# A change to a kernel

A Trainium2 kernel in raw Bass. Each change is traced through the code before it is run; then its result is given, and at the end why.

## The inputs

From the reference program:

~~~python
kernel_name = 'mk_seq_preln_d1_jaxref_r8_66da82'
_drawn_inputs = setup_inputs
def setup_inputs(seed: int=0):
    np.random.seed(seed)
    _w = jnp.asarray
    def _L0_attn_setup():
        import jax, jax.numpy as jnp
        import numpy as np
        key = jax.random.key(seed)
        ks = jax.random.split(key, 6)
        Bsz, S, H, N = (4, 512, 128, 32)
        return {'x': jax.random.normal(ks[0], (Bsz, S, H), jnp.float32), 'A': jax.random.normal(ks[1], (N, N), jnp.float32) * 0.01, 'Bm': jax.random.normal(ks[2], (N, N), jnp.float32) * 0.01, 'C': jax.random.normal(ks[3], (H, N), jnp.float32) * 0.01, 'D': jnp.full((H,), 0.01, jnp.float32), 'W_in': jax.random.normal(ks[4], (N, H), jnp.float32) / np.sqrt(H).astype(np.float32), 'b_in': jnp.zeros((N,), jnp.float32)}
    _L0_attn_in = _L0_attn_setup()
    def _L0_ffn_setup():
        import jax, jax.numpy as jnp
        import numpy as np
        D_MODEL = 128
        NUM_EXPERTS = 8
        HIDDEN = 512
        TOP_K = 2
        key = jax.random.key(seed)
        ks = jax.random.split(key, 6)
        x = jax.random.normal(ks[0], (2, 128, D_MODEL), dtype=jnp.float32)
        gate_w = jax.random.normal(ks[1], (NUM_EXPERTS, D_MODEL), dtype=jnp.float32) * (1.0 / np.sqrt(D_MODEL))
        w1 = jax.random.normal(ks[2], (NUM_EXPERTS, HIDDEN, D_MODEL), dtype=jnp.float32) * (1.0 / np.sqrt(D_MODEL))
        b1 = jax.random.normal(ks[3], (NUM_EXPERTS, HIDDEN), dtype=jnp.float32) * 0.01
        w2 = jax.random.normal(ks[4], (NUM_EXPERTS, D_MODEL, HIDDEN), dtype=jnp.float32) * (1.0 / np.sqrt(HIDDEN))
        b2 = jax.random.normal(ks[5], (NUM_EXPERTS, D_MODEL), dtype=jnp.float32) * 0.01
        return {'x': x, 'gate_w': gate_w, 'w1': w1, 'b1': b1, 'w2': w2, 'b2': b2}
    _L0_ffn_in = _L0_ffn_setup()
    _d = {'L0_attn_x': _L0_attn_in['x'], 'L0_attn_A': _L0_attn_in['A'], 'L0_attn_Bm': _L0_attn_in['Bm'], 'L0_attn_C': _L0_attn_in['C'], 'L0_attn_D': _L0_attn_in['D'], 'L0_attn_W_in': _L0_attn_in['W_in'], 'L0_attn_b_in': _L0_attn_in['b_in'], 'L0_ffn_gate_w': _L0_ffn_in['gate_w'], 'L0_ffn_w1': _L0_ffn_in['w1'], 'L0_ffn_b1': _L0_ffn_in['b1'], 'L0_ffn_w2': _L0_ffn_in['w2'], 'L0_ffn_b2': _L0_ffn_in['b2']}
    _x0 = _d['L0_attn_x']
    _d['L0_attn_x'] = jax.random.normal(jax.random.fold_in(jax.random.key(seed), 1), (16, 256, 128), dtype=_x0.dtype)
    del _x0
    return _d
def setup_inputs(seed=0):
    import zlib
    import numpy as np
    out = dict(_drawn_inputs(seed))
    spreads = {'L0_attn_D': (0.009999999776482582, 0.6), 'L0_attn_b_in': (0.0, 0.8)}
    factors = {'L0_attn_A': 8.0,
     'L0_attn_Bm': 3.528,
     'L0_attn_C': 3.329,
     'L0_attn_W_in': 3.179,
     'L0_ffn_b1': 8.0,
     'L0_ffn_b2': 8.0}
    for name, (base, spread) in spreads.items():
        noise = np.random.default_rng([zlib.crc32(name.encode()), seed]).standard_normal(out[name].shape)
        drawn = base * np.exp(spread * noise) if base else spread * noise
        out[name] = jnp.asarray(drawn.astype(out[name].dtype))
    for name, factor in factors.items():
        out[name] = (out[name] * factor).astype(out[name].dtype)
    return out
~~~

## The kernel

This version passes the check below. Lines that stand in the diff are not repeated here, as marked.

~~~python
import concourse.bass as bass
from concourse import mybir
from contextlib import ExitStack
FP32 = mybir.dt.float32
ALU = mybir.AluOpType
ACT = mybir.ActivationFunctionType
AX = mybir.AxisListType
P = 128
D = 128
N = 32
J = 4
TILES = 8
COLS = TILES * J
SEQ_CHUNKS = 64
SEQS = 2
G = 4
GT = TILES // G
DOUBLINGS = 6
E = 8
# ... lines 20 to 26 stand in the diff
            return ctx.enter_context(nc.sbuf_tensor(name, shape, dt))
        def sem(name):
            return ctx.enter_context(nc.semaphore(name))
        bank = [ctx.enter_context(nc.psum_tensor(f"bank{k}", [P, 512], FP32)) for k in range(8)]
        x_sb = sb("x_sb", [P, TILES, J, D])
        A_sb = sb("A_sb", [N, N])
        AT_sb = sb("AT_sb", [N, N])
        BmT_sb = sb("BmT_sb", [N, N])
        Bm_sb = sb("Bm_sb", [N, N])
        CT_sb = sb("CT_sb", [N, D])
        Win_sb = sb("Win_sb", [N, D])
# ... lines 38 to 50 stand in the diff
        sq = sb("sq", [N, DOUBLINGS, 2, N])
        sqrep = sb("sqrep", [N, DOUBLINGS, G, N])
        bd = sb("bd", [P, DOUBLINGS, P])
        Gst = sb("Gst", [D, (2 * J - 1) * N])
        Msum = sb("Msum", [N, J, N])
        v0 = sb("v0", [N, 1])
        BA = sb("BA", [N, P])
        hbias = sb("hbias", [P, 1])
        bdC = sb("bdC", [P, J, D])
        Rc = sb("Rc", [P, J, D])
        stats = sb("stats", [P, COLS, 6])
        mean = sb("mean", [P, COLS])
        var = sb("var", [P, COLS])
# ... lines 64 to 87 stand in the diff
        s_v = sem("s_v")
        s_a = sem("s_a")
        s_set = sem("s_set")
        s_st = sem("s_st")
        s_var = sem("s_var")
        s_sd = sem("s_sd")
        s_xh = sem("s_xh")
        s_T = sem("s_T")
        s_xhT = sem("s_xhT")
        s_H = sem("s_H")
        s_hloc = sem("s_hloc")
        s_e = sem("s_e")
        s_sc = sem("s_sc")
        s_car = sem("s_car")
        s_y = sem("s_y")
        s_x2 = sem("s_x2")
        s_xd = sem("s_xd")
        s_T2 = sem("s_T2")
        s_xhT2 = sem("s_xhT2")
# ... lines 107 to 152 stand in the diff
                    pool.wait_ge(s_x[h], 16)
# ... lines 154 to 166 stand in the diff
                act.wait_ge(s_var, layer + 1)
                nc.scalar.activation(sd[:, :], var[:, :], ACT.Sqrt).then_inc(s_sd, 1)
            root(0)
            with act.Fori(0, TILES) as i:
                act.wait_ge(s_T, i + 1)
                nc.scalar.activation(xhT[:, i, :, :], bank[0][:, :], ACT.Identity).then_inc(s_xhT, 1)
                act.wait_ge(s_H, i + 1)
                nc.scalar.activation(hloc[:, i, :], bank[1][:, 0:P], ACT.Identity,
                                     bias=hbias[:, :]).then_inc(s_hloc, 1)
            root(1)
            with act.Fori(0, TILES) as i:
# ... lines 178 to 196 stand in the diff
            def link(ins):
                chain[0] += 1
                ins.then_inc(s_v, 1)
                dve.wait_ge(s_v, chain[0])
            nc.vector.memset(Gst[:], 0.0)
            nc.vector.memset(bd[:], 0.0)
            link(nc.vector.memset(ebuf[:], 0.0))
            dve.wait_ge(s_small, 16 * SMALL)
            dve.wait_ge(s_pool, 3)
            nc.vector.tensor_copy(Apow[:, 0, :], ident[0:N, 0:N])
            nc.vector.tensor_copy(ATpow[:, 0, :], ident[0:N, 0:N])
            nc.vector.tensor_copy(Apow[:, 1, :], A_sb[:, :])
            nc.vector.tensor_copy(ATpow[:, 1, :], AT_sb[:, :]).then_inc(s_set, 1)
            S = bank[7]
            dve.wait_ge(s_pe, 1)
            nc.vector.tensor_copy(v0[:, :], bank[5][0:N, 0:1])
            for k in range(2, J + 1):
                dve.wait_ge(s_pe, k)
                nc.vector.tensor_copy(Apow[:, k, :], S[0:N, 0:N])
                nc.vector.tensor_copy(ATpow[:, k, :], S[0:N, N:2 * N]).then_inc(s_set, 1)
            link(nc.vector.tensor_copy(sq[:, 0, :, :].rearrange("n a m -> n (a m)"), S[0:N, 0:2 * N]))
            for k in range(J + 1):
                nc.vector.tensor_copy(ATrep[:, k, :, :], ATpow[:, k, :].unsqueeze(1).to_broadcast([N, G, N]))
            nc.vector.tensor_copy(Msum[:, 0, :], Apow[:, 0, :])
            link(nc.vector.tensor_tensor(Msum[:, 1, :], Apow[:, 0, :], Apow[:, 1, :], ALU.add))
            link(nc.vector.tensor_tensor(Msum[:, 2, :], Msum[:, 1, :], Apow[:, 2, :], ALU.add))
            nc.vector.tensor_tensor(Msum[:, 3, :], Msum[:, 2, :], Apow[:, 3, :], ALU.add).then_inc(s_set, 1)
            for k in range(DOUBLINGS):
                nc.vector.tensor_copy(sqrep[:, k, :, :],
                                      sq[:, k, 1, :].unsqueeze(1).to_broadcast([N, G, N])).then_inc(s_set, 1)
                dve.wait_ge(s_pe, J + 1 + k)
                if k < DOUBLINGS - 1:
                    nc.vector.tensor_copy(sq[:, k + 1, :, :].rearrange("n a m -> n (a m)"), S[0:N, 0:2 * N])
                for g in range(G):
                    last = nc.vector.tensor_copy(bd[N * g:N * g + N, k, N * g:N * g + N],
                                                 S[N * g:N * g + N, 2 * N:3 * N])
                if k < DOUBLINGS - 1:
                    link(last)
                else:
                    last.then_inc(s_set, 1)
            dve.wait_ge(s_pe, J + 1 + DOUBLINGS)
            nc.vector.tensor_copy(BA[:, :], S[0:N, 0:P]).then_inc(s_set, 1)
            dve.wait_ge(s_pe, J + 2 + DOUBLINGS)
            nc.vector.tensor_copy(Gst[:, (J - 1) * N:(2 * J - 1) * N], S[:, 0:J * N])
            nc.vector.tensor_copy(hbias[:, :], S[:, J * N:J * N + 1]).then_inc(s_set, 1)
            dve.wait_ge(s_pe, J + 3 + DOUBLINGS)
            nc.vector.tensor_copy(Rc[:, :, :].rearrange("n j d -> n (j d)"), bank[6][:, :]).then_inc(s_set, 1)
            def statistics(i, src):
                for j in range(J):
                    last = nc.vector.bn_stats(stats[:, bass.ds(J * i + j, 1), :].rearrange("p a s -> p (a s)"),
                                              src[:, i, j, :])
                last.then_inc(s_st, 1)
            def moments(layer):
                dve.wait_ge(s_st, TILES * (layer + 1))
                nc.vector.tensor_tensor(mean[:, :], stats[:, :, 1], stats[:, :, 4], ALU.add)
                nc.vector.tensor_tensor(tn[:, :], stats[:, :, 1], stats[:, :, 4], ALU.subtract)
                link(nc.vector.tensor_tensor(var[:, :], stats[:, :, 2], stats[:, :, 5], ALU.add))
                nc.vector.tensor_scalar(mean[:, :], mean[:, :], 0.5, None, ALU.mult)
                link(nc.vector.tensor_tensor(tn[:, :], tn[:, :], tn[:, :], ALU.mult))
                link(nc.vector.tensor_scalar(tn[:, :], tn[:, :], 0.25, EPS, ALU.mult, ALU.add))
                nc.vector.scalar_tensor_tensor(var[:, :], var[:, :], 1.0 / D, tn[:, :],
                                               ALU.mult, ALU.add).then_inc(s_var, 1)
                dve.wait_ge(s_sd, layer + 1)
                link(nc.vector.reciprocal(rs[:, :], sd[:, :]))
                link(nc.vector.tensor_tensor(tn[:, :], rs[:, :], rs[:, :], ALU.mult))
                link(nc.vector.tensor_tensor(tn[:, :], tn[:, :], var[:, :], ALU.mult))
                link(nc.vector.tensor_scalar(tn[:, :], tn[:, :], -0.5, 1.5, ALU.mult, ALU.add))
# ... lines 264 to 270 stand in the diff
            for h in range(2):
                dve.wait_ge(s_x[h], 16)
            with dve.Fori(0, TILES) as i:
                statistics(i, x_sb)
            moments(0)
            with dve.Fori(0, TILES) as i:
                normalise(i, x_sb)
            dve.wait_ge(s_hloc, TILES)
            for g in range(G):
                last = nc.vector.tensor_copy(
                    ebuf[N * g:N * g + N, :, 1:],
                    hloc[P - N:P, GT * g:GT * g + GT, :].rearrange("n t (s c) -> n (t s) c", s=SEQS))
            last.then_inc(s_e, 1)
            for k in range(DOUBLINGS):
                step = 1 << k
                dve.wait_ge(s_sc, k + 1)
                dve.wait_ge(s_e, k + 1)
                nc.vector.tensor_tensor(
                    ebuf[:, :, 1 + step:], ebuf[:, :, 1 + step:],
                    bank[2][:, 0:GT * P].rearrange("n (s c) -> n s c", c=SEQ_CHUNKS)[:, :, 0:SEQ_CHUNKS - step],
                    ALU.add).then_inc(s_e, 1)
            dve.wait_ge(s_e, DOUBLINGS + 1)
            nc.vector.tensor_copy(cbuf[:, :, :].rearrange("n t (s c) -> n (t s) c", s=SEQS),
                                  ebuf[:, :, 0:SEQ_CHUNKS]).then_inc(s_car, 1)
            dve.wait_ge(s_xd, TILES)
            for i in range(TILES):
                dve.wait_ge(s_y, i + 1)
                x_tile = x_sb[:, i, :, :].rearrange("q j d -> q (j d)")
                nc.vector.tensor_tensor(x_tile, x_tile, bank[i % 2][:, :], ALU.add).then_inc(s_x2, 1)
                dve.wait_ge(s_x2, i + 1)
                statistics(i, x_sb)
# ... lines 302 to 348 stand in the diff
            mm = nc.tensor.matmul
            pe.wait_ge(s_small, 16 * SMALL)
            pe.wait_ge(s_pool, 3)
            pe.wait_ge(s_set, 1)
            mm(bank[5][0:N, 0:1], BmT_sb[:, :], bin_sb[:, :], start=True, stop=True).then_inc(s_pe, 1)
            for k in range(2, J + 1):
                pe.wait_ge(s_set, k - 1)
                mm(S[0:N, 0:N], AT_sb[:, :], Apow[:, k - 1, :], start=True, stop=True)
                mm(S[0:N, N:2 * N], A_sb[:, :], ATpow[:, k - 1, :], start=True, stop=True).then_inc(s_pe, 1)
            for k in range(DOUBLINGS):
                pe.wait_ge(s_set, J + 2 + k)
                mm(S[0:N, 0:N], sq[:, k, 1, :], sq[:, k, 0, :], start=True, stop=True)
                mm(S[0:N, N:2 * N], sq[:, k, 0, :], sq[:, k, 1, :], start=True, stop=True)
                mm(S[:, 2 * N:3 * N], sqrep[:, k, :, :].rearrange("n g m -> n (g m)"), ident[0:N, 0:N],
                   start=True, stop=True).then_inc(s_pe, 1)
            base = J + 1 + DOUBLINGS
            pe.wait_ge(s_set, base + 1)
            mm(S[0:N, 0:P], Bm_sb[:, :], Apow[:, 0:J, :].rearrange("n j m -> n (j m)"),
               start=True, stop=True).then_inc(s_pe, 1)
            pe.wait_ge(s_set, base + 2)
            mm(S[:, 0:P], Win_sb[:, :], BA[:, :], start=True, stop=True)
            mm(S[:, P:P + 1], Msum[:, :, :].rearrange("n j m -> n (j m)"), v0[:, :],
               start=True, stop=True).then_inc(s_pe, 1)
            for j in range(J):
                last = mm(bank[6][:, j * D:j * D + D], ATrep[:, j + 1, :, :].rearrange("n g m -> n (g m)"),
                          CT_sb[:, :], start=True, stop=True)
            last.then_inc(s_pe, 1)
            pe.wait_ge(s_set, base + 4)
# ... lines 377 to 383 stand in the diff
                    last = mm(bank[1][:, 0:P], Gst[:, (J - 1 - j) * N:(2 * J - 1 - j) * N], xhT[:, i, j, :],
                              start=(j == 0), stop=(j == J - 1))
                last.then_inc(s_H, 1)
            for k in range(DOUBLINGS):
                pe.wait_ge(s_e, k + 1)
                mm(bank[2][:, 0:GT * P].rearrange("n (s c) -> n s c", c=SEQ_CHUNKS), bd[:, k, :], ebuf[:, :, 1:],
                   start=True, stop=True).then_inc(s_sc, 1)
            pe.wait_ge(s_car, 1)
            for i in range(TILES):
                g = i // GT
                if i >= 2:
                    pe.wait_ge(s_x2, i - 1)
                mm(bank[i % 2][:, :], hloc[:, i, :], bdC[:, :, :].rearrange("n j d -> n (j d)"),
                   start=True, stop=False)
                mm(bank[i % 2][:, :], cbuf[N * g:N * g + N, i % GT, :],
                   Rc[N * g:N * g + N, :, :].rearrange("n j d -> n (j d)"), start=False, stop=True).then_inc(s_y, 1)
            pe.wait_ge(s_x2, TILES)
# ... lines 401 to 440 stand in the diff
    import concourse.bacc as bacc
    from concourse.bass_utils import run_bass_kernel_spmd
    a = [np.asarray(v) for v in (L0_attn_x, L0_attn_A, L0_attn_Bm, L0_attn_C, L0_attn_D, L0_attn_W_in, L0_attn_b_in,
                                 L0_ffn_gate_w, L0_ffn_w1, L0_ffn_b1, L0_ffn_w2, L0_ffn_b2)]
    x, A, Bm, C, Dv, W_in, b_in, gate_w, w1, b1, w2, b2 = a
# ... lines 446 to 462 stand in the diff
~~~

## The check

Each version is built for the chip and then run in the instruction-level simulator with its race detector on. The run must end, and the outputs must be finite and agree with the reference within bounds. A version can fail by a data race, a semaphore race, a deadlock, NaN or inf, wrong values, a read of memory that it has not written, or a refusal by the build. The simulator fills memory that was never written with NaN and refuses most reads of bytes that still belong to an earlier tile.

## Change 1, to the kernel above

~~~diff
--- before.py
+++ after.py
@@ -20,7 +20,21 @@
 HID = 512
 HC = HID // P
 EPS = 1e-5
-def build(nc, x, A, AT, BmT, Bm, CT, Dv, W_in, b_in, gateT, w1T, b1, w2T, b2, out):
+TOKENS = TILES * J * P
+TOP = 2
+B = 2 * P
+UB = B // P
+NB = (TOP * TOKENS + E * (B - 1)) // B
+NU = NB * UB
+ROW = D + E
+WST = HID + HC * D + HC + 1
+RING = 4
+LOOPED = (NB - RING + 1) // RING * RING
+HALF = TOKENS // 2
+FP16 = mybir.dt.float16
+BF16 = mybir.dt.bfloat16
+I32 = mybir.dt.int32
+def build(nc, x, A, AT, BmT, Bm, CT, Dv, W_in, b_in, gateT, wall, xg, out):
     ctx = ExitStack()
     with ctx:
         def sb(name, shape, dt=FP32):
@@ -38,13 +52,19 @@
         bin_sb = sb("bin_sb", [N, 1])
         Dbc = sb("Dbc", [P, D])
         gateT_sb = sb("gateT_sb", [D, E])
-        w1_sb = sb("w1_sb", [D, E, HID])
-        b1_sb = sb("b1_sb", [P, E * HC])
-        w2_sb = sb("w2_sb", [P, E, HC, D])
-        b2_sb = sb("b2_sb", [D, E])
+        w_sb = sb("w_sb", [P, E, WST])
         ident = sb("ident", [P, P])
-        esel = sb("esel", [E, E, P])
         eiota = sb("eiota", [P, COLS, E])
+        lower = sb("lower", [P, P], BF16)
+        ones = sb("ones", [P, P], BF16)
+        restart = sb("restart", [P, E, COLS])
+        steps = sb("steps", [P, E, TOKENS // B])
+        biota = sb("biota", [1, NB, E])
+        riota = sb("riota", [P, P], FP16)
+        uiota = sb("uiota", [P, NU], FP16)
+        code = sb("code", [P, TOP * COLS])
+        spare = sb("spare", [P, NB, UB])
+        zrow = sb("zrow", [P, ROW])
         Apow = sb("Apow", [N, J + 1, N])
         ATpow = sb("ATpow", [N, J + 1, N])
         ATrep = sb("ATrep", [N, J + 1, G, N])
@@ -64,24 +84,44 @@
         sd = sb("sd", [P, COLS])
         rs = sb("rs", [P, COLS])
         tn = sb("tn", [P, COLS])
-        xh = sb("xh", [P, TILES, J, D])
+        xh = sb("xh", [P, TILES, J, ROW])
         xhT = sb("xhT", [D, TILES, J, P])
         hloc = sb("hloc", [P, TILES, P])
         ebuf = sb("ebuf", [P, GT * SEQS, SEQ_CHUNKS + 1])
         cbuf = sb("cbuf", [P, GT, P])
         lg = sb("lg", [P, COLS, E])
-        comb = sb("comb", [P, COLS, E])
-        tmp = sb("tmp", [P, 4, COLS, E])
+        ex = sb("ex", [P, COLS, E])
+        pr = sb("pr", [P, COLS, E])
+        oh = sb("oh", [P, TOP, COLS, E])
+        both = sb("both", [P, COLS, E], BF16)
         r1 = sb("r1", [P, 6, COLS])
-        combT = sb("combT", [E, TILES, J * P])
-        hsb = sb("hsb", [P, HC, 512])
-        bcs = sb("bcs", [P, 512])
-        tt = sb("tt", [P, 512])
-        acc = sb("acc", [P, 512])
+        tot = sb("tot", [P, E, COLS])
+        upto = sb("upto", [P, E, COLS])
+        cmp_ = sb("cmp_", [P, E, TOKENS // B])
+        nblk = sb("nblk", [P, E])
+        cum = sb("cum", [P, E])
+        first = sb("first", [P, E])
+        bcmp = sb("bcmp", [1, NB, E])
+        bexp = sb("bexp", [1, NB])
+        bexp_i = sb("bexp_i", [1, NB], I32)
+        slot = sb("slot", [P, TOP * COLS])
+        slot_i = sb("slot_i", [P, 3, TOP * COLS], I32)
+        s_in = sb("s_in", [P, 2, TOP * COLS])
+        R = sb("R", [P, TOP * COLS, P], FP16)
+        O = sb("O", [P, TOP * COLS, NU], FP16)
+        dc = sb("dc", [P, 2, NU])
+        idx = sb("idx", [P, NU], I32)
+        ring_i = sb("ring_i", [P, RING * UB], I32)
+        xr = sb("xr", [P, RING, UB, ROW])
+        xgT = sb("xgT", [D, 2, B])
+        wst = sb("wst", [P, 2, WST])
+        hsb = sb("hsb", [P, HC, B])
+        yT = sb("yT", [D, B])
+        ys = sb("ys", [P, 2, UB, D])
         s_small = sem("s_small")
         s_x = [sem(f"s_x{i}") for i in range(2)]
-        s_w1 = sem("s_w1")
-        s_w2 = sem("s_w2")
+        s_w = sem("s_w")
+        s_const = sem("s_const")
         s_id = sem("s_id")
         s_pool = sem("s_pool")
         s_pe = sem("s_pe")
@@ -107,46 +147,85 @@
         s_g = sem("s_g")
         s_exp = sem("s_exp")
         s_lgm = sem("s_lgm")
-        s_cT = sem("s_cT")
-        s_cTs = sem("s_cTs")
+        s_zero = sem("s_zero")
+        s_both = sem("s_both")
+        s_rank = sem("s_rank")
+        s_share = sem("s_share")
+        s_res = sem("s_res")
+        s_rows = sem("s_rows")
+        s_RO = sem("s_RO")
+        s_idx = sem("s_idx")
+        s_be = sem("s_be")
+        s_ring = sem("s_ring")
+        s_gat = [sem(f"s_gat{k}") for k in range(RING)]
+        s_tx = sem("s_tx")
+        s_xgT = sem("s_xgT")
+        s_wst = sem("s_wst")
         s_up = sem("s_up")
         s_h = sem("s_h")
-        s_bc = sem("s_bc")
-        s_bcs = sem("s_bcs")
         s_dn = sem("s_dn")
-        s_free = sem("s_free")
-        s_add = sem("s_add")
-        s_oT = sem("s_oT")
-        s_yo = sem("s_yo")
-        s_out = sem("s_out")
+        s_yT = sem("s_yT")
+        s_ot = sem("s_ot")
+        s_ys = sem("s_ys")
+        s_sca = [sem(f"s_sca{k}") for k in range(2)]
         block = ctx.enter_context(nc.Block())
         x_v = x.rearrange("(i q j) d -> i q (j d)", q=P, j=J)
-        out_v = out.rearrange("(i q j) d -> i q (j d)", q=P, j=J)
-        SMALL = 11 + G
+        out_v = out[0:TOKENS, :].rearrange("(i q j) d -> i q (j d)", q=P, j=J)
+        xg_v = xg[0:TOKENS, :].rearrange("(i q j) w -> i q j w", q=P, j=J)
+        CONSTS = 3 + 6 + 2 * TOP + 2
+        SMALL = 9 + G
+        def scattered(turn, k):
+            return 16 * UB * (turn * (RING // 2) + k // 2 + 2)
         @block.sync
         def _(sp):
             for h in range(2):
                 sp.dma_start(x_sb[:, 4 * h:4 * h + 4, :, :].rearrange("q i j d -> q i (j d)"),
                              x_v[4 * h:4 * h + 4].rearrange("i q n -> q i n")).then_inc(s_x[h], 16)
-            sp.dma_start(w1_sb[:, :, :], w1T).then_inc(s_w1, 16)
-            sp.dma_start(w2_sb[:, :, :, :], w2T).then_inc(s_w2, 16)
+            sp.dma_start(w_sb[:, :, :], wall).then_inc(s_w, 16)
             with sp.Fori(0, TILES) as i:
-                sp.wait_ge(s_yo, i + 1)
+                sp.wait_ge(s_x2, i + 1)
                 sp.dma_start(out_v[bass.ds(i, 1)].rearrange("a q n -> q (a n)"),
-                             x_sb[:, bass.ds(i, 1), :, :].rearrange("q a j d -> q (a j d)")).then_inc(s_out, 16)
-            sp.wait_ge(s_out, 16 * TILES)
+                             x_sb[:, bass.ds(i, 1), :, :].rearrange("q a j d -> q (a j d)")).then_inc(s_res, 16)
+            with sp.Fori(0, TILES) as i:
+                sp.wait_ge(s_xh, TILES + i + 1)
+                sp.dma_start(xg_v[bass.ds(i, 1), :, :, 0:D].rearrange("a q j d -> q (a j) d"),
+                             xh[:, bass.ds(i, 1), :, 0:D].rearrange("q a j d -> q (a j) d")).then_inc(s_rows, 16)
+            sp.wait_ge(s_share, 1)
+            for i in range(TILES):
+                sp.dma_start(xg_v[i, :, :, D:ROW], xh[:, i, :, D:ROW]).then_inc(s_rows, 16)
         @block.gpsimd
         def _(pool):
             nc.gpsimd.memset(ident[:], 0.0).then_inc(s_id, 1)
-            nc.gpsimd.memset(esel[:], 1.0).then_inc(s_id, 1)
             nc.gpsimd.memset(bdC[:], 0.0).then_inc(s_id, 1)
-            pool.wait_ge(s_id, 3)
+            pool.wait_ge(s_id, 2)
             nc.gpsimd.affine_select(out=ident[:], in_=ident[:], compare_op=ALU.not_equal, fill=1.0, base=0,
                                     pattern=[[-1, P]], channel_multiplier=1).then_inc(s_pool, 1)
-            nc.gpsimd.affine_select(out=esel[:], in_=esel[:], compare_op=ALU.is_equal, fill=0.0, base=0,
-                                    pattern=[[-1, E], [0, P]], channel_multiplier=1).then_inc(s_pool, 1)
-            nc.gpsimd.iota(eiota[:], [[0, COLS], [-1, E]], base=E, channel_multiplier=0,
-                           allow_small_or_imprecise_dtypes=True).then_inc(s_pool, 1)
+            nc.gpsimd.memset(zrow[:], 0.0).then_inc(s_zero, 1)
+            pool.wait_ge(s_zero, 1)
+            for u in range(UB):
+                past = TOKENS + P * u
+                nc.gpsimd.dma_start(out[past:past + P, :], zrow[:, 0:D]).then_inc(s_sca[0], 16)
+                nc.gpsimd.dma_start(xg[past:past + P, :], zrow[:, :]).then_inc(s_sca[1], 16)
+            nc.gpsimd.memset(ones[:], 1.0).then_inc(s_const, 1)
+            nc.gpsimd.memset(lower[:], 1.0).then_inc(s_const, 1)
+            nc.gpsimd.memset(restart[:], 1.0).then_inc(s_const, 1)
+            def count(dst, pattern, base=0, q=0):
+                nc.gpsimd.iota(dst, pattern, base=base, channel_multiplier=q,
+                               allow_small_or_imprecise_dtypes=True).then_inc(s_const, 1)
+            count(eiota[:], [[0, COLS], [-1, E]], base=E)
+            count(steps[:], [[0, E], [B, TOKENS // B]])
+            count(biota[:], [[1, NB], [0, E]])
+            count(riota[:], [[1, P]])
+            count(uiota[:], [[1, NU]])
+            for m in range(2 * TOP):
+                count(code[:, m * COLS // 2:(m + 1) * COLS // 2], [[J * P, TILES // 2], [1, J]],
+                      base=1 if m % 2 else -HALF, q=J)
+            count(spare[:], [[0, NB], [P, UB]], base=TOKENS - HALF, q=1)
+            pool.wait_ge(s_const, 3)
+            nc.gpsimd.affine_select(out=lower[:], in_=lower[:], compare_op=ALU.is_gt, fill=0.0, base=0,
+                                    pattern=[[1, P]], channel_multiplier=-1).then_inc(s_const, 1)
+            nc.gpsimd.affine_select(out=restart[:], in_=restart[:], compare_op=ALU.not_equal, fill=0.0, base=0,
+                                    pattern=[[0, E], [1, COLS]], channel_multiplier=0).then_inc(s_const, 1)
             pool.wait_ge(s_small, 16 * SMALL)
             with pool.Fori(0, TILES) as i:
                 for h in range(2):
@@ -154,13 +233,43 @@
                 pool.wait_ge(s_xh, i + 1)
                 nc.gpsimd.tensor_tensor(x_sb[:, i, :, :], x_sb[:, i, :, :],
                                         Dbc[:, :].unsqueeze(1).to_broadcast([P, J, D]), ALU.add).then_inc(s_xd, 1)
+            def gather(turn, k):
+                pool.wait_ge(s_rows, 16 * 2 * TILES)
+                pool.wait_ge(s_ring, RING * turn + k + 1)
+                for u in range(UB):
+                    nc.gpsimd.indirect_dma_start(
+                        out=xr[:, k, u, :], out_offset=None, in_=xg,
+                        in_offset=bass.IndirectOffsetOnAxis(ap=ring_i[:, UB * k + u:UB * k + u + 1], axis=0),
+                    ).then_inc(s_gat[k], 16)
+            def scatter(turn, k):
+                pool.wait_ge(s_ys, RING * turn + k + 1)
+                pool.wait_ge(s_res, 16 * TILES)
+                pool.wait_ge(s_sca[(k + 1) % 2], scattered(turn, k - 1))
+                for u in range(UB):
+                    nc.gpsimd.indirect_dma_start(
+                        out=out, in_=ys[:, k % 2, u, :], in_offset=None, compute_op=ALU.add,
+                        out_offset=bass.IndirectOffsetOnAxis(ap=ring_i[:, UB * k + u:UB * k + u + 1], axis=0),
+                    ).then_inc(s_sca[k % 2], 16)
+            pool.wait_ge(s_sca[1], 16 * UB)
+            for b in range(RING - 1):
+                gather(0, b)
+            with pool.Fori(0, LOOPED // RING) as turn:
+                for k in range(RING):
+                    gather(turn + (k + RING - 1) // RING, (k + RING - 1) % RING)
+                    scatter(turn, k)
+            for b in range(LOOPED, NB):
+                if b + RING - 1 < NB:
+                    gather((b + RING - 1) // RING, (b + RING - 1) % RING)
+                scatter(b // RING, b % RING)
+            for b in (NB - 2, NB - 1):
+                pool.wait_ge(s_sca[b % 2], scattered(b // RING, b % RING))
         @block.scalar
         def _(act):
             for dst, src in ((A_sb, A), (AT_sb, AT), (BmT_sb, BmT), (Bm_sb, Bm), (CT_sb, CT), (Win_sb, W_in),
-                             (bin_sb, b_in), (gateT_sb, gateT), (b1_sb, b1), (b2_sb, b2)):
+                             (bin_sb, b_in), (gateT_sb, gateT)):
                 act.dma_start(dst[:, :], src).then_inc(s_small, 16)
             act.dma_start(Dbc[:, :], Dv.rearrange("(a d) -> a d", a=1).to_broadcast([P, D])).then_inc(s_small, 16)
-            act.wait_ge(s_id, 3)
+            act.wait_ge(s_id, 2)
             for g in range(G):
                 act.dma_start(bdC[N * g:N * g + N, g, :], CT).then_inc(s_small, 16)
             def root(layer):
@@ -178,19 +287,34 @@
                 act.wait_ge(s_T2, i + 1)
                 nc.scalar.activation(xhT[:, i, :, :], bank[0][:, :], ACT.Identity).then_inc(s_xhT2, 1)
             act.wait_ge(s_lgm, 1)
-            nc.scalar.activation(tmp[:, 1, :, :], tmp[:, 0, :, :], ACT.Exp).then_inc(s_exp, 1)
-            with act.Fori(0, TILES) as i:
-                act.wait_ge(s_cT, i + 1)
-                nc.scalar.activation(combT[:, i, :], bank[0][0:E, :], ACT.Identity).then_inc(s_cTs, 1)
-            with act.Fori(0, TILES) as i:
-                for e in range(E):
-                    act.wait_ge(s_bc, E * i + e + 1)
-                    act.wait_ge(s_free, E * i + e + 1)
-                    nc.scalar.activation(bcs[:, :], bank[4][:, :], ACT.Identity).then_inc(s_bcs, 1)
-                    for c in range(HC):
-                        act.wait_ge(s_up, HC * (E * i + e) + c + 1)
-                        nc.scalar.activation(hsb[:, c, :], bank[c][:, :], ACT.Relu,
-                                             bias=b1_sb[:, HC * e + c:HC * e + c + 1]).then_inc(s_h, 1)
+            nc.scalar.activation(ex[:, :, :], lg[:, :, :], ACT.Exp).then_inc(s_exp, 1)
+            def stage(b, k):
+                e = nc.scalar.value_load(bexp_i[0:1, bass.ds(b, 1)], min_val=0, max_val=E - 1)
+                nc.scalar.activation(wst[:, k % 2, :], w_sb[:, bass.ds(e, 1), :].rearrange("p a n -> p (a n)"),
+                                     ACT.Identity).then_inc(s_wst, 1)
+            def hidden(b, k):
+                for c in range(HC):
+                    act.wait_ge(s_up, HC * b + c + 1)
+                    nc.scalar.activation(hsb[:, c, :], bank[c][:, 0:B], ACT.Relu,
+                                         bias=wst[:, k % 2, WST - 1 - HC + c:WST - HC + c]).then_inc(s_h, 1)
+            act.wait_ge(s_w, 16)
+            act.wait_ge(s_be, 1)
+            stage(0, 0)
+            stage(1, 1)
+            act.wait_ge(s_wst, 2)
+            hidden(0, 0)
+            with act.Fori(0, LOOPED // RING) as turn:
+                for k in range(RING):
+                    b = RING * turn + k
+                    hidden(b + 1, k + 1)
+                    stage(b + 2, k)
+                    act.wait_ge(s_wst, b + 3)
+            for b in range(LOOPED, NB):
+                if b + 1 < NB:
+                    hidden(b + 1, b + 1)
+                if b + 2 < NB:
+                    stage(b + 2, b)
+                    act.wait_ge(s_wst, b + 3)
         @block.vector
         def _(dve):
             chain = [0]
@@ -264,7 +388,7 @@
                 link(nc.vector.tensor_tensor(rs[:, :], rs[:, :], tn[:, :], ALU.mult))
             def normalise(i, src):
                 for j in range(J):
-                    last = nc.vector.tensor_scalar(xh[:, i, j, :], src[:, i, j, :],
+                    last = nc.vector.tensor_scalar(xh[:, i, j, 0:D], src[:, i, j, :],
                                                    mean[:, bass.ds(J * i + j, 1)], rs[:, bass.ds(J * i + j, 1)],
                                                    ALU.subtract, ALU.mult)
                 last.then_inc(s_xh, 1)
@@ -302,47 +426,115 @@
             moments(1)
             with dve.Fori(0, TILES) as i:
                 normalise(i, x_sb)
+            dve.wait_ge(s_const, CONSTS)
             dve.wait_ge(s_g, 1)
-            l, ex, pr, oh = tmp[:, 0, :, :], tmp[:, 1, :, :], tmp[:, 2, :, :], tmp[:, 3, :, :]
-            def wide(a):
-                return a.unsqueeze(2).to_broadcast([P, COLS, E])
+            def wide(a, n=E):
+                return a.unsqueeze(2).to_broadcast([P, a.shape[1], n])
             G3 = bank[5][:, 0:COLS * E].rearrange("p (t e) -> p t e", e=E)
-            link(nc.vector.tensor_copy(lg[:, :, :], G3))
-            link(nc.vector.tensor_reduce(r1[:, 0, :], lg[:, :, :], AX.X, ALU.max))
-            nc.vector.tensor_tensor(l, lg[:, :, :], wide(r1[:, 0, :]), ALU.subtract).then_inc(s_lgm, 1)
+            link(nc.vector.tensor_reduce(r1[:, 0, :], G3, AX.X, ALU.max))
+            nc.vector.tensor_tensor(lg[:, :, :], G3, wide(r1[:, 0, :]), ALU.subtract).then_inc(s_lgm, 1)
             dve.wait_ge(s_lgm, 1)
-            link(nc.vector.scalar_tensor_tensor(pr, l, 0.0, eiota[:, :, :], ALU.is_equal, ALU.mult))
-            link(nc.vector.tensor_reduce(r1[:, 1, :], pr, AX.X, ALU.max))
-            link(nc.vector.tensor_tensor(oh, eiota[:, :, :], wide(r1[:, 1, :]), ALU.is_equal))
-            link(nc.vector.scalar_tensor_tensor(pr, oh, -3e38, l, ALU.mult, ALU.add))
-            link(nc.vector.tensor_reduce(r1[:, 2, :], pr, AX.X, ALU.max))
-            link(nc.vector.tensor_tensor(pr, pr, wide(r1[:, 2, :]), ALU.is_equal))
-            link(nc.vector.tensor_tensor(pr, pr, eiota[:, :, :], ALU.mult))
-            link(nc.vector.tensor_reduce(r1[:, 3, :], pr, AX.X, ALU.max))
-            link(nc.vector.tensor_tensor(pr, eiota[:, :, :], wide(r1[:, 3, :]), ALU.is_equal))
-            link(nc.vector.tensor_tensor(oh, oh, pr, ALU.add))
+            link(nc.vector.scalar_tensor_tensor(pr[:, :, :], lg[:, :, :], 0.0, eiota[:, :, :],
+                                                ALU.is_equal, ALU.mult))
+            link(nc.vector.tensor_reduce(r1[:, 1, :], pr[:, :, :], AX.X, ALU.max))
+            link(nc.vector.tensor_tensor(oh[:, 0, :, :], eiota[:, :, :], wide(r1[:, 1, :]), ALU.is_equal))
+            link(nc.vector.scalar_tensor_tensor(pr[:, :, :], oh[:, 0, :, :], -3e38, lg[:, :, :], ALU.mult, ALU.add))
+            link(nc.vector.tensor_reduce(r1[:, 2, :], pr[:, :, :], AX.X, ALU.max))
+            link(nc.vector.tensor_tensor(pr[:, :, :], pr[:, :, :], wide(r1[:, 2, :]), ALU.is_equal))
+            link(nc.vector.tensor_tensor(pr[:, :, :], pr[:, :, :], eiota[:, :, :], ALU.mult))
+            link(nc.vector.tensor_reduce(r1[:, 3, :], pr[:, :, :], AX.X, ALU.max))
+            link(nc.vector.tensor_tensor(oh[:, 1, :, :], eiota[:, :, :], wide(r1[:, 3, :]), ALU.is_equal))
+            nc.vector.tensor_tensor(both[:, :, :], oh[:, 0, :, :], oh[:, 1, :, :], ALU.add).then_inc(s_both, 1)
             dve.wait_ge(s_exp, 1)
-            link(nc.vector.tensor_reduce(r1[:, 4, :], ex, AX.X, ALU.add))
+            link(nc.vector.tensor_reduce(r1[:, 4, :], ex[:, :, :], AX.X, ALU.add))
             link(nc.vector.reciprocal(r1[:, 4, :], r1[:, 4, :]))
-            link(nc.vector.tensor_tensor(pr, ex, wide(r1[:, 4, :]), ALU.mult))
-            link(nc.vector.tensor_tensor(pr, pr, oh, ALU.mult))
-            link(nc.vector.tensor_reduce(r1[:, 4, :], pr, AX.X, ALU.add))
+            dve.wait_ge(s_both, 1)
+            link(nc.vector.tensor_tensor(pr[:, :, :], ex[:, :, :], wide(r1[:, 4, :]), ALU.mult))
+            link(nc.vector.tensor_tensor(pr[:, :, :], pr[:, :, :], both[:, :, :], ALU.mult))
+            link(nc.vector.tensor_reduce(r1[:, 4, :], pr[:, :, :], AX.X, ALU.add))
             link(nc.vector.reciprocal(r1[:, 4, :], r1[:, 4, :]))
-            nc.vector.tensor_tensor(comb[:, :, :], pr, wide(r1[:, 4, :]), ALU.mult).then_inc(s_free, 1)
-            with dve.Fori(0, TILES) as i:
-                for e in range(E):
-                    if e >= 2:
-                        dve.wait_ge(s_add, (E - 1) * i + e - 1)
-                    dve.wait_ge(s_bcs, E * i + e + 1)
-                    dve.wait_ge(s_dn, E * i + e + 1)
-                    nc.vector.scalar_tensor_tensor((tt if e else acc)[:, :], bank[5][:, :], b2_sb[:, e:e + 1],
-                                                   bcs[:, :], ALU.add, ALU.mult).then_inc(s_free, 1)
-                    if e:
-                        dve.wait_ge(s_free, E * i + e + 2)
-                        nc.vector.tensor_tensor(acc[:, :], acc[:, :], tt[:, :], ALU.add).then_inc(s_add, 1)
-                dve.wait_ge(s_oT, i + 1)
-                x_tile = x_sb[:, bass.ds(i, 1), :, :].rearrange("q a j d -> q (a j d)")
-                nc.vector.tensor_tensor(x_tile, x_tile, bank[6][:, :], ALU.add).then_inc(s_yo, 1)
+            nc.vector.tensor_tensor(xh[:, :, :, D:ROW].rearrange("q i j e -> q (i j) e"), pr[:, :, :],
+                                    wide(r1[:, 4, :]), ALU.mult).then_inc(s_share, 1)
+            dve.wait_ge(s_rank, 1)
+            link(nc.vector.tensor_copy(tot[:, :, :], bank[7][:, 0:COLS * E].rearrange("p (t e) -> p e t", e=E)))
+            link(nc.vector.tensor_tensor_scan(upto[:, :, :].rearrange("p e t -> p (e t)"),
+                                              restart[:, :, :].rearrange("p e t -> p (e t)"),
+                                              tot[:, :, :].rearrange("p e t -> p (e t)"), 0.0, ALU.mult, ALU.add))
+            nc.vector.tensor_tensor(tot[:, :, :], upto[:, :, :], tot[:, :, :], ALU.subtract)
+            link(nc.vector.tensor_tensor(cmp_[:, :, :], wide(upto[:, :, COLS - 1], TOKENS // B), steps[:, :, :],
+                                         ALU.is_gt))
+            link(nc.vector.tensor_reduce(nblk[:, :], cmp_[:, :, :], AX.X, ALU.add))
+            link(nc.vector.tensor_tensor_scan(cum[:, :], ones[:, 0:E], nblk[:, :], 0.0, ALU.mult, ALU.add))
+            link(nc.vector.tensor_tensor(first[:, :], cum[:, :], nblk[:, :], ALU.subtract))
+            nc.vector.tensor_tensor(bcmp[:, :, :], biota[:, :, :], cum[0:1, :].unsqueeze(1).to_broadcast([1, NB, E]),
+                                    ALU.is_ge)
+            link(nc.vector.scalar_tensor_tensor(tot[:, :, :], wide(first[:, :], COLS), float(B), tot[:, :, :],
+                                                ALU.mult, ALU.add))
+            link(nc.vector.tensor_reduce(bexp[:, :], bcmp[:, :, :], AX.X, ALU.add))
+            nc.vector.tensor_scalar(bexp_i[:, :], bexp[:, :], float(E - 1), None, ALU.min).then_inc(s_be, 1)
+            link(nc.vector.tensor_tensor(lg[:, :, :], bank[6][:, 0:COLS * E].rearrange("p (t e) -> p t e", e=E),
+                                         tot[:, :, :].rearrange("p e t -> p t e"), ALU.add))
+            for k in range(TOP):
+                link(nc.vector.tensor_tensor(oh[:, k, :, :], oh[:, k, :, :], lg[:, :, :], ALU.mult))
+            link(nc.vector.tensor_reduce(slot[:, :], oh[:, :, :, :].rearrange("p k t e -> p (k t) e"), AX.X, ALU.add))
+            link(nc.vector.tensor_copy(slot_i[:, 0, :], slot[:, :]))
+            nc.vector.tensor_scalar(slot_i[:, 1, :], slot_i[:, 0, :], P - 1, None, ALU.bitwise_and)
+            link(nc.vector.tensor_scalar(slot_i[:, 2, :], slot_i[:, 0, :], P.bit_length() - 1, None,
+                                         ALU.logical_shift_right))
+            link(nc.vector.tensor_copy(s_in[:, :, :], slot_i[:, 1:3, :]))
+            with dve.Fori(0, TOP * COLS // 8) as t:
+                for m in range(8):
+                    n = 8 * t + m
+                    nc.vector.tensor_scalar(R[:, bass.ds(n, 1), :].rearrange("p a r -> p (a r)"), riota[:, :],
+                                            s_in[:, 0, bass.ds(n, 1)], None, ALU.is_equal)
+                    last = nc.vector.tensor_scalar(O[:, bass.ds(n, 1), :].rearrange("p a u -> p (a u)"), uiota[:, :],
+                                                   s_in[:, 1, bass.ds(n, 1)], code[:, bass.ds(n, 1)],
+                                                   ALU.is_equal, ALU.mult)
+                last.then_inc(s_RO, 1)
+            dve.wait_ge(s_idx, 1)
+            a = bank[4][:, 0:NU]
+            nc.vector.scalar_tensor_tensor(dc[:, 1, :], a, 0.0, spare[:, :, :].rearrange("p b u -> p (b u)"),
+                                           ALU.is_equal, ALU.mult)
+            link(nc.vector.tensor_scalar(dc[:, 0, :], a, 0.0, -1.0, ALU.is_gt, ALU.mult))
+            link(nc.vector.scalar_tensor_tensor(dc[:, 0, :], a, float(HALF), dc[:, 0, :], ALU.add, ALU.add))
+            link(nc.vector.tensor_tensor(idx[:, :], dc[:, 0, :], dc[:, 1, :], ALU.add))
+            def ring(b, k):
+                nc.vector.tensor_copy(ring_i[:, UB * k:UB * k + UB], idx[:, bass.ds(UB * b, UB)]).then_inc(s_ring, 1)
+            def rows_in(b, k):
+                dve.wait_ge(s_tx, b + 1)
+                nc.vector.tensor_copy(xgT[:, k % 2, :], bank[6][:, 0:B]).then_inc(s_xgT, 1)
+            def rows_out(turn, k):
+                b = RING * turn + k
+                dve.wait_ge(s_dn, b + 1)
+                nc.vector.tensor_scalar(yT[:, :], bank[4][:, 0:B], wst[:, k % 2, WST - 1:WST], None,
+                                        ALU.add).then_inc(s_yT, 1)
+                e = nc.vector.value_load(bexp_i[0:1, bass.ds(b, 1)], min_val=0, max_val=E - 1)
+                dve.wait_ge(s_ot, b + 1)
+                dve.wait_ge(s_sca[k % 2], scattered(turn, k - 2))
+                for u in range(UB):
+                    last = nc.vector.tensor_scalar(ys[:, k % 2, u, :], bank[5][:, u * P:u * P + P],
+                                                   xr[:, k, u, bass.ds(e + D, 1)], None, ALU.mult)
+                last.then_inc(s_ys, 1)
+            for b in range(RING - 1):
+                ring(b, b)
+            dve.wait_ge(s_wst, 2)
+            rows_in(0, 0)
+            rows_in(1, 1)
+            with dve.Fori(0, LOOPED // RING) as turn:
+                for k in range(RING):
+                    b = RING * turn + k
+                    rows_out(turn, k)
+                    rows_in(b + 2, k)
+                    dve.wait_ge(s_sca[(k + 1) % 2], scattered(turn, k - 1))
+                    ring(b + RING - 1, (k + RING - 1) % RING)
+            for b in range(LOOPED, NB):
+                turn, k = b // RING, b % RING
+                rows_out(turn, k)
+                if b + 2 < NB:
+                    rows_in(b + 2, k)
+                if b + RING - 1 < NB:
+                    dve.wait_ge(s_sca[(k + 1) % 2], scattered(turn, k - 1))
+                    ring(b + RING - 1, (k + RING - 1) % RING)
         @block.tensor
         def _(pe):
             S = bank[7]
@@ -377,7 +569,7 @@
             for i in range(TILES):
                 pe.wait_ge(s_xh, i + 1)
                 for j in range(J):
-                    last = nc.tensor.transpose(bank[0][:, j * P:j * P + P], xh[:, i, j, :], ident[:, :])
+                    last = nc.tensor.transpose(bank[0][:, j * P:j * P + P], xh[:, i, j, 0:D], ident[:, :])
                 last.then_inc(s_T, 1)
                 pe.wait_ge(s_xhT, i + 1)
                 for j in range(J):
@@ -401,40 +593,65 @@
             for i in range(TILES):
                 pe.wait_ge(s_xh, TILES + i + 1)
                 for j in range(J):
-                    last = nc.tensor.transpose(bank[0][:, j * P:j * P + P], xh[:, i, j, :], ident[:, :])
+                    last = nc.tensor.transpose(bank[0][:, j * P:j * P + P], xh[:, i, j, 0:D], ident[:, :])
                 last.then_inc(s_T2, 1)
                 pe.wait_ge(s_xhT2, i + 1)
                 for j in range(J):
                     c = (J * i + j) * E
                     last = mm(bank[5][:, c:c + E], xhT[:, i, j, :], gateT_sb[:, :], start=True, stop=True)
             last.then_inc(s_g, 1)
-            pe.wait_ge(s_free, 1)
-            for i in range(TILES):
-                if i:
-                    pe.wait_ge(s_cTs, i)
-                for j in range(J):
-                    last = nc.tensor.transpose(bank[0][0:E, j * P:j * P + P], comb[:, J * i + j, :], ident[:, :])
-                last.then_inc(s_cT, 1)
-            pe.wait_ge(s_cTs, TILES)
-            pe.wait_ge(s_w1, 16)
-            pe.wait_ge(s_w2, 16)
-            with pe.Fori(0, TILES) as i:
-                for e in range(E):
-                    mm(bank[4][:, :], esel[:, e, :], combT[:, bass.ds(i, 1), :].rearrange("e a n -> e (a n)"),
-                       start=True, stop=True).then_inc(s_bc, 1)
-                    for c in range(HC):
-                        mm(bank[c][:, :], w1_sb[:, e, c * P:c * P + P],
-                           xhT[:, bass.ds(i, 1), :, :].rearrange("d a j q -> d (a j q)"),
-                           start=True, stop=True).then_inc(s_up, 1)
-                    pe.wait_ge(s_free, E * i + e + 1)
-                    for c in range(HC):
-                        pe.wait_ge(s_h, HC * (E * i + e) + c + 1)
-                        last = mm(bank[5][:, :], w2_sb[:, e, c, :], hsb[:, c, :], start=(c == 0), stop=(c == HC - 1))
-                    last.then_inc(s_dn, 1)
-                pe.wait_ge(s_add, (E - 1) * i + E - 1)
-                for j in range(J):
-                    last = nc.tensor.transpose(bank[6][:, j * P:j * P + P], acc[:, j * P:j * P + P], ident[:, :])
-                last.then_inc(s_oT, 1)
+            pe.wait_ge(s_const, CONSTS)
+            pe.wait_ge(s_both, 1)
+            mm(bank[6][:, 0:COLS * E], lower[:, :], both[:, :, :].rearrange("p t e -> p (t e)"), start=True, stop=True)
+            mm(bank[7][:, 0:COLS * E], ones[:, :], both[:, :, :].rearrange("p t e -> p (t e)"),
+               start=True, stop=True).then_inc(s_rank, 1)
+            for n in range(TOP * COLS):
+                if n % 8 == 0:
+                    pe.wait_ge(s_RO, n // 8 + 1)
+                last = mm(bank[4][:, 0:NU], R[:, n, :], O[:, n, :], start=(n == 0), stop=(n == TOP * COLS - 1))
+            last.then_inc(s_idx, 1)
+            def rows_in(turn, k):
+                pe.wait_ge(s_gat[k], 16 * UB * (turn + 1))
+                for u in range(UB):
+                    last = nc.tensor.transpose(bank[6][:, u * P:u * P + P], xr[:, k, u, 0:D], ident[:, :])
+                last.then_inc(s_tx, 1)
+            def up(b, k):
+                pe.wait_ge(s_wst, b + 1)
+                pe.wait_ge(s_xgT, b + 1)
+                for c in range(HC):
+                    mm(bank[c][:, 0:B], wst[:, k % 2, c * P:c * P + P], xgT[:, k % 2, :],
+                       start=True, stop=True).then_inc(s_up, 1)
+            def down(b, k):
+                for c in range(HC):
+                    pe.wait_ge(s_h, HC * b + c + 1)
+                    last = mm(bank[4][:, 0:B], wst[:, k % 2, HID + c * D:HID + c * D + D], hsb[:, c, :],
+                              start=(c == 0), stop=(c == HC - 1))
+                last.then_inc(s_dn, 1)
+            def rows_out(b):
+                pe.wait_ge(s_yT, b + 1)
+                for u in range(UB):
+                    last = nc.tensor.transpose(bank[5][:, u * P:u * P + P], yT[:, u * P:u * P + P], ident[:, :])
+                last.then_inc(s_ot, 1)
+            rows_in(0, 0)
+            pe.wait_ge(s_xgT, 1)
+            rows_in(0, 1)
+            up(0, 0)
+            down(0, 0)
+            with pe.Fori(0, LOOPED // RING) as turn:
+                for k in range(RING):
+                    b = RING * turn + k
+                    up(b + 1, k + 1)
+                    rows_out(b)
+                    rows_in(turn + (k + 2) // RING, (k + 2) % RING)
+                    down(b + 1, k + 1)
+            for b in range(LOOPED, NB):
+                if b + 1 < NB:
+                    up(b + 1, b + 1)
+                rows_out(b)
+                if b + 2 < NB:
+                    rows_in((b + 2) // RING, (b + 2) % RING)
+                if b + 1 < NB:
+                    down(b + 1, b + 1)
 def kernel(L0_attn_x, L0_attn_A, L0_attn_Bm, L0_attn_C, L0_attn_D, L0_attn_W_in, L0_attn_b_in,
            L0_ffn_gate_w, L0_ffn_w1, L0_ffn_b1, L0_ffn_w2, L0_ffn_b2):
     import numpy as np
@@ -446,17 +663,17 @@
     laid = {
         "x": x.reshape(TILES * J * P, D), "A": A, "AT": A.T, "BmT": Bm.T, "Bm": Bm, "CT": C.T, "Dv": Dv,
         "W_in": W_in, "b_in": b_in.reshape(N, 1), "gateT": gate_w.T,
-        "w1T": w1.transpose(2, 0, 1),
-        "b1": b1.reshape(E, HC, P).transpose(2, 0, 1).reshape(P, E * HC),
-        "w2T": w2.transpose(0, 2, 1).reshape(E, HC, P, D).transpose(2, 0, 1, 3),
-        "b2": b2.T,
+        "wall": np.concatenate([w1.transpose(2, 0, 1),
+                                w2.transpose(0, 2, 1).reshape(E, HC, P, D).transpose(2, 0, 1, 3).reshape(P, E, HC * D),
+                                b1.reshape(E, HC, P).transpose(2, 0, 1), b2.T.reshape(D, E, 1)], axis=2),
     }
     laid = {k: np.ascontiguousarray(v) for k, v in laid.items()}
     nc = bacc.Bacc("TRN2", target_bir_lowering=False, num_devices=1)
     args = [nc.dram_tensor(k, v.shape, mybir.dt.float32, kind="ExternalInput").ap() for k, v in laid.items()]
     by = dict(zip(laid, args))
-    out = nc.dram_tensor("out", (TILES * J * P, D), mybir.dt.float32, kind="ExternalOutput").ap()
+    out = nc.dram_tensor("out", (TOKENS + B, D), mybir.dt.float32, kind="ExternalOutput").ap()
+    xg = nc.dram_tensor("xg", (TOKENS + B, ROW), mybir.dt.float32, kind="Internal").ap()
     build(nc, by["x"], by["A"], by["AT"], by["BmT"], by["Bm"], by["CT"], by["Dv"], by["W_in"], by["b_in"],
-          by["gateT"], by["w1T"], by["b1"], by["w2T"], by["b2"], out)
+          by["gateT"], by["wall"], xg, out)
     r = run_bass_kernel_spmd(nc, [laid], core_ids=[0])
-    return r.results[0]["out"].reshape(x.shape)
+    return r.results[0]["out"][0:TOKENS].reshape(x.shape)
~~~

### Trace

1. Hunks in order.
- Constants: TOKENS=4096, B=256, UB=2, NB=10232//256=39, NU=78, ROW=136, WST=1029, RING=4, LOOPED=36, HALF=2048. `build` now takes `wall` and `xg`.
- Buffers: `w_sb` replaces the four weight and bias buffers. `esel`, `comb`, `tmp` and `combT` go. Routing, ring and staging buffers come. `xh` rows widen to 136.
- Semaphores: `s_const`, `s_zero`, `s_both`, `s_rank`, `s_RO`, `s_idx`, `s_be`, `s_ring`, `s_gat[4]`, `s_sca[2]` and others are added. SMALL becomes 9+G.
- Sync: one weight load, residual rows to `out`, rows and shares to `xg`.
- Pool: `esel` memset and select removed, `eiota` moved under `count`, constants added, gather and scatter loops added.
- Scalar: 8 loads in the loop, `s_id` wait 2, `stage` and `hidden`.
- Vector: routing, slots, `R`/`O`, ring and block loops. `normalise` writes 0:D.
- Tensor: transposes read 0:D. Rank, index and block matmuls use banks 0-6 and 7.
- Host: packed weights, `out` of 4352 rows, internal `xg`.

2. Small loads. Scalar issues 8 loads in the tuple loop, 1 for `Dbc` and G=4 for `bdC`, 13 in all, and `SMALL = 9 + G` is 13. The waits at `16 * SMALL` = 208 are met if these DMAs are issued. The four for `bdC` sit behind `act.wait_ge(s_id, 2)`. Pool increments `s_id` at `memset(ident[:], 0.0)` and `memset(bdC[:], 0.0)`, which is 2. Both `s_id` waits were lowered from 3 to match the lost `esel` memset.

3. Constants count. `CONSTS = 3 + 6 + 2 * TOP + 2` = 15. The increments are 3 memsets (ones, lower, restart), 5 counts (eiota, steps, biota, riota, uiota), 4 `code` counts, 1 `spare` count and 2 selects, 15 in all. `pool.wait_ge(s_const, 3)` before the two selects needs the first three increments. They come from earlier instructions of one in-order queue, and the skill page on the GPSIMD engine warns only that the eight cores run apart between instructions. Each completion increment comes after all eight cores, so it covers the memsets it waits for if increments land in issue order. Nothing here stops.

4. Which increments left with the removed Pool lines? Before, `s_pool` was raised three times: by the `ident` select, by the `esel` select and by `iota(eiota...)`. After:
- the `ident` select keeps `.then_inc(s_pool, 1)`;
- the `esel` select is deleted;
- `eiota` is written by `count(eiota[:], [[0, COLS], [-1, E]], base=E)`, and `count` ends in `.then_inc(s_const, 1)`.

So the Pool block raises `s_pool` once.

5. Which waits on `s_pool` remain? In the Vector block, between the hunks ending at old line 196 and starting at old line 264, the printed unchanged text has `dve.wait_ge(s_small, 16 * SMALL)` and then `dve.wait_ge(s_pool, 3)`. In the Tensor block, before the hunk at old line 377, the unchanged text has `pe.wait_ge(s_small, 16 * SMALL)` and then `pe.wait_ge(s_pool, 3)`. No hunk touches either line, and no new definition rescales the literal 3.

6. Could another engine supply the missing two? The omitted kernel lines all stand in the diff or its context. Sync raises `s_x`, `s_w`, `s_res` and `s_rows`. Scalar raises `s_small`, `s_sd`, `s_xhT`, `s_hloc`, `s_xhT2`, `s_exp`, `s_wst`, `s_up`-fed `s_h` and no `s_pool`. Vector and Tensor raise no `s_pool` in printed or diffed lines. The highest value `s_pool` reaches is 1.

7. Running from the start by hand. Pool sets `ident` and `bdC`, `s_id`=2, then `s_pool`=1. It runs the zero rows and the constants, reaches `s_const`=15, passes `s_small`=208 and stops in its first trip at `pool.wait_ge(s_xh, 1)`. Vector does its three memsets, raises `s_v` to 1, passes `s_small`, then stands at `s_pool >= 3` with 1. Tensor passes `s_small` and stands at the same value. Tensor's `s_pe` and Vector's `s_set` never move. Scalar waits in `root(0)` on `s_var >= 1`, which only Vector raises. Sync issues the `x` and weight loads and waits on `s_x2 >= 1`. All five engines are held, and no pending DMA raises a semaphore that frees one.

8. Correction to the list in step 6: `s_up` belongs to Tensor; Scalar only waits on it and raises `s_h`. The conclusion about `s_pool` is unchanged.

9. Remaining places, briefly. Scatter counts: `scattered(turn, k)` = 32·(2·turn + k//2 + 2). Block 0 gives 64 on `s_sca[0]`: 32 from the zero rows and 32 from its own two DMAs. Block 38 (turn 9, k=2) gives 32·21=672, from 1 zero pair and 20 even blocks. Block 37 (k=1) gives 640, from 1 pair and 19 odd blocks. These agree. Does scatter 0 overtake the zeroing of `out`? Vector's `dve.wait_ge(s_sca[k % 2], scattered(turn, k - 2))` is 32 at block 0 and precedes `s_ys`, on which Pool waits.

10. Duplicate rows in one scatter. The skill page on DMA says a repeated destination index loses additions. Used slots of one block belong to one expert, whose tokens are distinct. Empty slots get 4096+128u+q, distinct per u and q and below 4352. For neighbouring blocks, `pool.wait_ge(s_sca[(k + 1) % 2], scattered(turn, k - 1))` completes b-1 before b.

11. Index code. Tokens 0..2047 are coded -2048..-1 and tokens 2048..4095 are coded 1..2048, all exact in fp16. The decode adds 2048 and subtracts 1 for positive codes, and zero falls to `spare`. The rank is strict: `lower` keeps m-k>0. The last slot is below 39·256=9984, so `slot >> 7` stays at most 77 for NU=78.

12. Gather inputs. `s_rows` receives 8+8 DMAs of 16, that is 256, and the wait is `16 * 2 * TILES` = 256. The spare rows of `xg` are covered by `pool.wait_ge(s_sca[1], 16 * UB)`.

13. Space. The largest buffers are `w_sb` 32928, `xh` 17408, `x_sb`, `xhT` and `R` 16384 each, `O` 9984 and `wst` 8232, together 117704 bytes per partition. The rest is roughly 60 KB, well under the approximately 208 KiB the skill page on SBUF calls usable. PSUM stays at eight banks.

14. Weighing. The routing arithmetic, block counts and scatter ordering close on paper, but none of them is ever reached. The lost increments of `s_pool` are certain on every schedule and are met in the setup phase, before any compute on the inputs. The first failure expected is that Vector and Tensor wait for `s_pool >= 3` while it can only reach 1: a deadlock.

Verdict before the run: it deadlocks (chance of passing: 2 in 100).

### Result

The version deadlocked.

~~~text
DeadlockException: Deadlock detected!
simulate(): machine quiescent with 18 timeline(s) still parked — deadlock:
  core 0 I-1704: parked on SemWait { wait: SyncWait { sync_type: semaphore, id: 106, ant_name: Some("s_pool"), wait_mode: sem_ge_imm, wait_value: Some(3), wait_reg: None }, receive_overhead_ns: 12 }
  core 0 I-2246: parked on SemWait { wait: SyncWait { sync_type: semaphore, id: 123, ant_name: Some("s_x2"), wait_mode: sem_ge_reg, wait_value: None, wait_reg: Some("SP_tmp_60") }, receive_overhead_ns: 0 }
  core 0 I-2249: parked on SemWait { wait: SyncWait { sync_type: semaphore, id: 114, ant_name: Some("s_xh"), wait_mode: sem_ge_reg, wait_value: None, wait_reg: Some("Pool_tmp_144") }, receive_overhead_ns: 8 }
  core 0 I-336: parked on SemWait { wait: SyncWait { sync_type: semaphore, id: 112, ant_name: Some("s_var"), wait_mode: sem_ge_imm, wait_value: Some(1), wait_reg: None }, receive_overhead_ns: 8 }
  core 0 I-638: parked on SemWait { wait: SyncWait { sync_type: semaphore, id: 106, ant_name: Some("s_pool"), wait_mode: sem_ge_imm, wait_value: Some(3), wait_reg: None }, receive_overhead_ns: 7 }
[cut]
~~~

## Trying a fix

Steps 4 to 6 found it. I-1704 and the second printed `s_pool` wait ask for 3; the count ends at 1. The printed `s_x2`, `s_xh` and `s_var` waits follow from it; the message is then cut. Both literals must become 1; `CONSTS` guards `eiota`.

~~~diff
--- before.py
+++ after.py
@@ -327,5 +327,5 @@
             link(nc.vector.memset(ebuf[:], 0.0))
             dve.wait_ge(s_small, 16 * SMALL)
-            dve.wait_ge(s_pool, 3)
+            dve.wait_ge(s_pool, 1)
             nc.vector.tensor_copy(Apow[:, 0, :], ident[0:N, 0:N])
             nc.vector.tensor_copy(ATpow[:, 0, :], ident[0:N, 0:N])
@@ -541,5 +541,5 @@
             mm = nc.tensor.matmul
             pe.wait_ge(s_small, 16 * SMALL)
-            pe.wait_ge(s_pool, 3)
+            pe.wait_ge(s_pool, 1)
             pe.wait_ge(s_set, 1)
             mm(bank[5][0:N, 0:1], BmT_sb[:, :], bin_sb[:, :], start=True, stop=True).then_inc(s_pe, 1)
~~~

The `ident` select raises `s_pool` to 1, so both engines pass, and `ident` is complete by then. A hidden second fault is likely: `stage(b + 2, k)` overwrites `wst[:, k % 2, :]` after `s_up` of block b+1, while Vector's `yT` instruction of block b may still read its last column. Scalar waits on nothing that follows that read, so the race detector may object. Chance of passing: 35 in 100.

The patched version failed with a data race.

~~~text
RaceCondition: Single-core race (core 0)
WRITE(wst) without proper synchronization with prior op READ(wst) which is DVE instruction #410, but this WRITE is only synchronized with DVE instructions through #409.
Prior Instruction I-1428 : DVE TensorScalarPtr wait:S[s_dn]>=R[DVE_tmp_1425] out=[dt.float32@yT_set:[[256, 128], [1, 256]]] in=[dt.float32@bank4_set:[[512, 128], [1, 256]], dt.float32@wst_set+1028:[[2058, 128], [1, 1]]] op0=AluOpType.add reverse0=False op1=AluOpType.bypass reverse1=False apply_transpose=False is_tensor_scalar_addr=False is_scalar_tensor_tensor=False is_tensor_tensor_scan=False negate_second_output=False  update:S[s_yT]++1
Current Instruction I-474 : ACT Activation out=[dt.float32@wst_set:[[2058, 128], [1, 1029]]] in=[dt.float32@w_sb_set:R[Activation_tmp_472][[8232, 128], [1, 1029]], 0, 1, 0] func=ActivationFunctionType.Identity  update:S[s_wst]++1
~~~

### A second try, on top of the first

The `s_pool` deadlock is gone and the fault it hid shows. I-1428 is Vector's `yT` instruction in `rows_out`: it reads column 1028 of the even half of `wst`, which is `WST - 1`, as the bias of block b. I-474 is Scalar's activation in `stage`, rewriting columns 0 to 1028 of that half for block b+2. It is ordered only through Vector instruction #409, one short of #410.

Before `stage(b + 2, k)`, Scalar waits in `hidden(b + 1, k + 1)` on `s_up`. Tensor's `up(b + 1, k + 1)` follows `down(b, k)` and `s_xgT`, hence Vector's `rows_in` for block b+1, but not `yT` of block b. Tensor's own `s_yT` wait comes after those matmuls. Scalar must therefore wait for `s_yT` at b+1, in the loop and in the tail, where `stage(b + 2, b)` has the same gap.

~~~diff
--- before.py
+++ after.py
@@ -308,4 +308,5 @@
                     b = RING * turn + k
                     hidden(b + 1, k + 1)
+                    act.wait_ge(s_yT, b + 1)
                     stage(b + 2, k)
                     act.wait_ge(s_wst, b + 3)
@@ -314,4 +315,5 @@
                     hidden(b + 1, b + 1)
                 if b + 2 < NB:
+                    act.wait_ge(s_yT, b + 1)
                     stage(b + 2, b)
                     act.wait_ge(s_wst, b + 3)
~~~

Block b's `yT` instruction raises `s_yT` to b+1 and is Vector's last read of that half of `wst`, so the overwrite is ordered. It needs `down(b, k)` and earlier work, none of it waiting on `stage(b + 2, k)`, so no cycle forms. A later increment may come early, but it follows the counted ones in Vector's order. The remaining risk is a further hidden fault, in the indirect DMAs or the register-indexed reads. Chance of passing: 80 in 100.

The patched version passed the check.

The passing run confirms that lowering both `s_pool` waits and adding the `s_yT` wait suffices; no run was on a chip. The patch cures both faults and keeps the change. It gives up the overlap in which `stage(b + 2, k)` could start before block b's `yT` instruction was done, for the whole activation although only the last column is still being read. The tail's wait was not tested alone.

## Why change 1 failed

A wait above the total of all increments never passes; the rule comes from the code. Before the change, the `ident` and `esel` selects and the `eiota` iota gave three increments, so the literal 3 was met. At 1 the waits still cover `ident`, and `eiota`'s later readers stand behind `dve.wait_ge(s_const, CONSTS)`. A chip would hang too: the Trainium skill's page on debugging hangs lists unsatisfiable semaphore waits as a usual cause.

The second rule: a buffer may be rewritten only when the rewrite is ordered behind the last read of its old contents on every engine that reads it. `wst` has readers on Tensor, Scalar and Vector, and the failing version ordered the overwrite behind the first two alone. Before the change, Vector took this bias from `b2_sb`, which was loaded once and never rewritten, so no such wait was needed.

The trace in hindsight. The verdict was right about the first failure. Steps 4 to 6 decided it, and the parked waits agree with step 7. The first run never reached the block loops, so it settled nothing in steps 9 to 12; the patched version ran through them and passed.

The trace left one risk unexamined. Step 14 lets the routing arithmetic, block counts and scatter ordering close on paper, but no step asks when `stage(b + 2, k)` may rewrite its half of `wst`. The first try named that risk in its forecast, and its run showed it to be a data race. With only the `s_pool` waits mended, the version still failed.

To carry over. When a change deletes an instruction or moves it to another semaphore, recount every increment of the old semaphore against each wait on it, including waits in lines that the diff leaves untouched. When it adds a buffer that is written more than once, list every engine that reads it and find what orders the next overwrite behind each of those reads.
